# A change to a kernel

A Trainium2 kernel in raw Bass. Each change is traced through the code before it is run; then its result is given, and at the end why.

## The inputs

The reference program's inputs, by name, type and shape:

~~~text
x: float32 [2, 512, 512]
ctx_768: float32 [2, 8192, 384]
L0_xattn_Wq: float32 [512, 512]
L0_xattn_bq: float32 [512]
L0_xattn_Wk: float32 [384, 512]
L0_xattn_bk: float32 [512]
L0_xattn_Wv: float32 [384, 512]
L0_xattn_bv: float32 [512]
L0_xattn_W1: float32 [512, 1024]
L0_xattn_b1: float32 [1024]
L0_xattn_W2: float32 [1024, 512]
L0_xattn_b2: float32 [512]
L0_attn_ln1_g: float32 [512]
L0_attn_ln1_b: float32 [512]
L0_attn_ln2_g: float32 [512]
L0_attn_ln2_b: float32 [512]
L0_attn_rms_w: float32 [512]
L0_attn_in_proj_w: float32 [512, 1024]
L0_attn_conv_w: float32 [512, 4]
L0_attn_conv_b: float32 [512]
L0_attn_x_proj_w: float32 [512, 96]
L0_attn_dt_proj_w: float32 [64, 512]
L0_attn_dt_proj_b: float32 [512]
L0_attn_A_log: float32 [512, 16]
L0_attn_D_param: float32 [512]
L0_attn_out_proj_w: float32 [512, 512]
L0_attn_ffn_w1: float32 [512, 2048]
L0_attn_ffn_b1: float32 [2048]
L0_attn_ffn_w2: float32 [2048, 512]
L0_attn_ffn_b2: float32 [512]
L0_ffn_W_fc: float32 [2048, 512]
L0_ffn_b_fc: float32 [2048]
L0_ffn_A_fc: float32 [16, 512]
L0_ffn_B_fc: float32 [2048, 16]
L0_ffn_W_proj: float32 [512, 2048]
L0_ffn_b_proj: float32 [512]
L0_ffn_A_proj: float32 [16, 2048]
L0_ffn_B_proj: float32 [512, 16]
~~~

## The kernel

This version passes the check below. Parts that the changes do not touch are left out, as marked.

~~~python
from contextlib import ExitStack
import numpy as np
import concourse.bass as bass
from concourse import mybir
P = 128
F32 = mybir.dt.float32
F32R = mybir.dt.float32r
ALU = mybir.AluOpType
ACT = mybir.ActivationFunctionType
AX = mybir.AxisListType
NB = 2
NTOK = 512
# ... lines 13 to 17 left out
KC = CD // P
NH = 16
HD = D // NH
HG = P // HD
NG = NH // HG
CH = 1024
NCH = SEQ // CH
MT = CH // P
# ... lines 26 to 45 left out
UPG = HG * MT
# ... lines 47 to 59 left out
SIDE_UNITS = [("K", 0), ("V", 0), ("K", 1), ("V", 1)]
SIDE_AHEAD = 2
# ... lines 62 to 64 left out
TERMS = 3 * KC
VM = 2
PIECES = {"K": TERMS, "V": VM * TERMS}
# ... lines 68 to 74 left out
BURSTS = NGT * MT // BURST
ADDS = MT - 2
# ... lines 77 to 79 left out
SUM_BURST = MT // BURST
# ... lines 81 to 84 left out
def lead_in():
    side = [(kind, g, i) for kind, g in (("K", 0), ("K", 1), ("V", 0), ("V", 1)) for i in range(2)] + [("K", 2, 0)]
# ... lines 87 to 90 left out
    pieces = [(x, n) for x in side[4:7] for n in range(PIECES["V"])]
    share = -(-len(pieces) // (first - 2 - 2 * TERMS))
    for n, x in enumerate(work):
        order.append((x, None))
        if n % 2 == 0 and n // 2 < KD * KD:
            order.append((("Q", n // 2 // KD), range(n // 2 % KD, n // 2 % KD + 1)))
        if n < 2 * TERMS:
            order.append((side[2 + n // TERMS], range(n % TERMS, n % TERMS + 1)))
        elif n < first - 2:
            here = pieces[(n - 2 * TERMS) * share:(n - 2 * TERMS + 1) * share]
            for x in side[4:7]:
                mine = [m for y, m in here if y == x]
                if mine:
                    order.append((x, range(mine[0], mine[-1] + 1)))
        elif n < first - 2 + TERMS:
            r = n - first + 2
            order.append((side[7], range(r * VM, (r + 1) * VM)))
            order.append((side[8], range(r, r + 1)))
    return side, work, order
def work_at(i):
    u, items = i + SB_AHEAD, []
    if u + A_AHEAD < NGT * HG * A_UNITS:
        items.append(("A", u + A_AHEAD))
    if u % UPG == M_STEP and u // UPG + 1 < NGT:
        items.append(("M", u // UPG + 1))
    g, r = divmod(i - T_LAG, UPG)
    if 0 <= g < NGT and r == 0:
        items.append(("T", g))
    if 0 <= g < NGT and r == D_LAG and g % NG == NG - 1:
        items.append(("D", g // NG))
    return items
def side_at(i):
    n, r = divmod(i + SB_AHEAD + SIDE_EARLY, SIDE_SPAN)
    g, n = divmod(n, len(SIDE_UNITS))
    if g + SIDE_AHEAD < NGT and r < SIDE_STEPS:
        return (SIDE_UNITS[n][0], g + SIDE_AHEAD, SIDE_UNITS[n][1]), PIECES_AT[SIDE_UNITS[n][0]][r]
    return None
def last_piece(x, pieces):
    return x[0] != "Q" and pieces[-1] == PIECES[x[0]] - 1
def high_at(i):
    u = i + SB_AHEAD
    c, half = u // (NG * UPG) + 1, HIGH_AT.get(u % (NG * UPG))
    return [(c, half, f) for f in range(KC)] if half is not None and c < NB * NCH else []
def low_at(g, n):
    c = g // NG + 1
    if (g % NG, n) in LOW_AT and c < NB * NCH:
        return c, LOW_AT[g % NG, n]
    return None
LEAD_SIDE, LEAD_WORK, LEAD_IN = lead_in()
LEAD_PIECES = [(x, range(PIECES[x[0]])) for x in (("V", SIDE_AHEAD, 0), ("K", SIDE_AHEAD, 1))]
WORK_POS, SIDE_POS = {}, {}
for _x in LEAD_WORK + [x for i in range(STEPS) for x in work_at(i)]:
    WORK_POS[_x] = len(WORK_POS)
for _x in LEAD_SIDE + [(k, g, i) for g in range(SIDE_AHEAD, NGT) for k, i in SIDE_UNITS]:
    if _x not in SIDE_POS:
        SIDE_POS[_x] = len(SIDE_POS)
WORK_N, SIDE_N = len(WORK_POS), len(SIDE_POS)
assert WORK_N % WORK_BANKS == 0
# ... lines 149 to 154 stand in the diff
BEFORE_IN_BANK, _seen = {}, {}
# ... lines 156 to 161 stand in the diff
S_PER = NS // S_STEP
S_ALL = KD * S_PER
PAIRS = NB * S_ALL
EXP_LEAD = 3
XW2_1 = 0
NORM_1 = (2, 4, 6, 8, 9)
DIAG_1 = 9
TURN_1 = NORM_1[NT]
XZ_1 = TURN_1 + 2
CONV_1 = XZ_1 + KD
DBC_1 = CONV_1 + KD + 1
Z_1 = (DBC_1 - 1, DBC_1 + 1, DBC_1 + 2, DBC_1 + 3)
DT_1 = DBC_1 + 4
DELTA_1 = S_ALL - 2
GATE_0 = {S_ALL - 1: (0, 1, 2), S_ALL: (3,)}
GATE_1 = PAIRS - 2
MIX_0 = S_ALL
LN2_0 = MIX_0 + 1
TURN_2 = LN2_0 + NT // 2
FFN1_0 = TURN_2 + 1
FFN2_0 = FFN1_0 + F2 // P
MIX_AT = PAIRS - FFN2_0 + 2
AHEAD_1 = 4
W_HI = 7
RING = 4
PIECE = 4
PIECES_1 = F2 // P // PIECE
PER_BATCH = 2 * PIECES_1
def stage(b, name):
    n = {"ln_q_T": NT, "q": KD, "att_T": NT, "xw1": F1 // P, "xw2": NT, "rms_T": NT, "xz": 2 * KD, "dbc": 1,
         "dt": KD, "conv": KD, "ssm": KD, "mix_out": NT, "ln2_T": NT, "ffn1": F2 // P, "ffn2": NT, "ln3_T": NT, "lora1": 1,
         "fc": F2 // P, "lora2": 1, "proj": NT}[name]
    return [(b, name, i) for i in range(n)]
ALL_BANKS = tuple(range(8))
LOW, HIGH = ALL_BANKS[:4], ALL_BANKS[4:]
SEGMENTS = [
    ((2, 3, 4, 5), stage(0, "ln_q_T") + stage(0, "q") + stage(1, "ln_q_T") + stage(1, "q")),
    ((7, 2, 3, 4), stage(0, "att_T") + stage(0, "xw1")),
    (ALL_BANKS, stage(1, "att_T") + stage(0, "xw2")
     + stage(1, "xw1")[:AHEAD_1] + stage(0, "rms_T") + stage(0, "xz")[:6] + stage(0, "dbc") + stage(0, "dt")
     + stage(0, "xz")[6:] + stage(1, "xw1")[AHEAD_1:]),
    (LOW, stage(1, "xw2") + stage(1, "rms_T") + stage(1, "xz")[:KD] + stage(1, "conv") + stage(1, "xz")[KD:KD + 1]
     + stage(1, "dbc") + stage(1, "xz")[KD + 1:] + stage(1, "dt")
     + stage(0, "mix_out") + stage(0, "ln2_T") + stage(0, "ffn1") + stage(0, "ffn2")),
    (HIGH, stage(0, "ssm") + stage(1, "ssm") + stage(1, "mix_out") + stage(1, "ln2_T")),
    (HIGH + LOW, stage(1, "ffn1")[:8] + stage(0, "ln3_T") + stage(1, "ffn1")[8:] + stage(0, "lora1")
     + stage(1, "ffn2") + stage(0, "fc") + stage(0, "lora2") + stage(0, "proj")[:3] + stage(1, "ln3_T")
     + stage(0, "proj")[3:] + stage(1, "lora1") + stage(1, "fc") + stage(1, "lora2") + stage(1, "proj"))]
UNIT_BANK, UNIT_NTH, READY_AT = {}, {}, {}
_used, _signalled = [0] * 8, [0] * 8
for _banks, _units in SEGMENTS:
    for _n, _x in enumerate(_units):
        _k = _banks[_n % len(_banks)]
        UNIT_BANK[_x], UNIT_NTH[_x] = _k, _used[_k]
        _used[_k] += 1
        if _x[1] != "ssm":
            _signalled[_k] += 1
            READY_AT[_x] = _signalled[_k]
K = 1024
def emit(nc, t_in, out):
    with ExitStack() as ctx:
        def sem(name):
            return ctx.enter_context(nc.semaphore(name))
        def sb(name, shape, dt=F32, c=ctx):
            return c.enter_context(nc.sbuf_tensor(name, shape, dt))
        q_rows = nc.dram_tensor("q_rows", (2, P, KD, NTOK), F32, kind="Internal").ap()
        wk_rows = nc.dram_tensor("wk_rows", (NG, P, 2, KC, P), F32, kind="Internal").ap()
        o_rows = nc.dram_tensor("o_rows", (NB, P, NH * NT, HE), F32, kind="Internal").ap()
        bc_rows = nc.dram_tensor("bc_rows", (NB, 2, NS * NTOK), F32, kind="Internal").ap()
        s_ident = sem("s_ident")
        s_eps = sem("s_eps")
        s_negA = sem("s_negA")
        s_mhalf = sem("s_mhalf")
        s_small = sem("s_small")
        s_qw = [[sem(f"s_qw{i}{j}") for j in range(Q_PARTS)] for i in range(2)]
        s_absmax = sem("s_absmax")
        s_allmax = sem("s_allmax")
        s_quant = sem("s_quant")
        s_hsplit = sem("s_hsplit")
        s_wk = sem("s_wk")
        s_wv = sem("s_wv")
        s_whi = sem("s_whi")
        s_wlo = sem("s_wlo")
        s_wsave = sem("s_wsave")
        s_wkg = sem("s_wkg")
        s_ones2 = sem("s_ones2")
        s_chi = [sem(f"s_chi{i}") for i in range(2)]
        s_clo = [sem(f"s_clo{i}") for i in range(2)]
        s_vch = sem("s_vch")
        s_pre = sem("s_pre")
        s_bar = sem("s_bar")
        s_x = sem("s_x")
        s_wq = sem("s_wq")
        s_var = [sem(f"s_var{b}") for b in range(NB)]
        s_std = [sem(f"s_std{b}") for b in range(NB)]
        s_ready = [sem(f"s_ready{i}") for i in range(8)]
        s_free = [sem(f"s_free{i}") for i in range(8)]
        s_norm = [sem(f"s_norm{b}") for b in range(NB)]
        s_qsplit = sem("s_qsplit")
        s_qs = [sem(f"s_qs{g}") for g in range(NG)]
        s_qsave = sem("s_qsave")
        s_qload = sem("s_qload")
        s_osave = sem("s_osave")
        s_oload = [sem(f"s_oload{b}") for b in range(NB)]
        s_reset = sem("s_reset")
        s_ones = sem("s_ones")
        s_sel = sem("s_sel")
        s_zero = sem("s_zero")
        s_ctx = [sem(f"s_ctx{i}") for i in range(2)]
        s_work = sem("s_work")
        s_wfree = sem("s_wfree")
# ... lines 273 to 278 stand in the diff
        s_kept = sem("s_kept")
        s_seed = sem("s_seed")
        s_lowest = sem("s_lowest")
        s_dm = sem("s_dm")
        s_mrow = [sem(f"s_mrow{g}") for g in range(NG)]
        s_alpha = sem("s_alpha")
        s_resc = sem("s_resc")
        s_ot = sem("s_ot")
        s_dt = sem("s_dt")
        s_xr = [sem(f"s_xr{b}") for b in range(NB)]
        s_sb = sem("s_sb")
        s_exp = sem("s_exp")
        s_pv = sem("s_pv")
        s_sum = sem("s_sum")
        s_tail = sem("s_tail")
        s_den = sem("s_den")
        s_w = {n: sem(f"s_w_{n}") for n in ("bv", "w1", "w2", "m1b", "in", "outp", "m2s", "m3b", "row", "lora")}
        s_ring = [sem(f"s_ring{i}") for i in range(RING)]
        s_piece = sem("s_piece")
        s_lsplit = sem("s_lsplit")
        s_diag = sem("s_diag")
        s_hr = sem("s_hr")
        s_shift = sem("s_shift")
        s_rhi = sem("s_rhi")
        s_rlo = sem("s_rlo")
        s_row = sem("s_row")
        s_xc = sem("s_xc")
        s_conv = sem("s_conv")
        s_bcst = sem("s_bcst")
        s_bc = [sem(f"s_bc{i}") for i in range(2)]
        s_abs = sem("s_abs")
        s_ln = sem("s_ln")
        s_delta = sem("s_delta")
        s_dA = sem("s_dA")
        s_bx = sem("s_bx")
        s_scan = sem("s_scan")
        s_hc = sem("s_hc")
        s_ysum = sem("s_ysum")
        s_y = sem("s_y")
        s_fin_out = sem("s_fin_out")
        s_out = sem("s_out")
        ps = ctx.enter_context(nc.psum_tensor("ps", [P, 8, 512], F32))
        ident = sb("ident", [P, P])
        sel = sb("sel", [P, NG, HD])
        cols = sb("cols", [P, 96])
        stats = [sb(f"stats{b}", [P, NT, 6]) for b in range(NB)]
        mv = [sb(f"mv{b}", [P, NT, 2]) for b in range(NB)]
        std = [sb(f"std{b}", [P, NT]) for b in range(NB)]
        msq = [sb(f"msq{b}", [P, NT]) for b in range(NB)]
        negA = sb("negA", [P, KD, NS])
        qstat = sb("qstat", [P, 2, 4])
        qmax = sb("qmax", [P, Q_PARTS])
        warm = sb("warm", [P, 1])
        COL = {}
# ... lines 333 to 340 left out
        def bank(w):
            return ps[:, UNIT_BANK[w], :]
# ... lines 343 to 364 left out
        V = sb("V", [P, 2, MT, 2 * HG * HD], c=att)
# ... lines 366 to 389 left out
        def pair(name, at, shape, dt=F32):
            return [place(f"{name}{b}", at + 8 * K * b, shape, dt) for b in range(NB)]
        x_res = pair("x_res", 0, [P, NT, D])
        tn = pair("tn", 16 * K, [P, NT, D])
        dx = pair("dx", 16 * K, [P, KD, NTOK])
        tTl = pair("tTl", 16 * K, [P, KD, NTOK], F32R)
        tT = pair("tT", 32 * K, [P, KD, NTOK])
        hr = pair("hr", 32 * K, [P, NT, D])
        delta = pair("delta", 32 * K, [P, KD, NTOK])
        tTh = pair("tTh", 32 * K, [P, KD, NTOK], F32R)
        xa = pair("xa", 48 * K, [P, NT, D])
# ... lines 401 to 469 left out
        def piece_used(eng, n):
# ... lines 471 to 473 left out
            elif p < PER_BATCH - 1:
# ... lines 475 to 479 left out
        def work_bank(x):
            return ps[:, WORK_POS[x] % WORK_BANKS, :]
        def side_count(x):
            return SIDE_POS[x] + 1
        def side_freed(eng, x):
            eng.wait_ge({"K": s_kfree, "V": s_vfree}[x[0]], FREED[x])
# ... lines 486 to 496 left out
        def _(sp):
# ... lines 498 to 515 left out
            def next_queries(g):
                sp.wait_ge(s_sb, UPG * (NGB - NG + g + 1))
                for j in range(HG):
                    hi, lo = (q_rows[a, j * HD:(j + 1) * HD, g, :] for a in range(2))
                    for r, src in enumerate((hi, hi, lo)):
# ... lines 521 to 525 left out
            def stack_keys(g, i):
                part = slice(i * CH // 2, (i + 1) * CH // 2)
                for j in range(HG):
                    hi = KH[j * HD:(j + 1) * HD, part].bitcast(F32)
                    lo = KL[j * HD:(j + 1) * HD, part].bitcast(F32)
                    for r, src in enumerate((hi, lo, hi)):
                        sp.dma_start(ks[r * HD:(r + 1) * HD, keys_of(g, j), part].bitcast(F32), src
                                     ).then_inc(s_ks[i][j], 16)
            def max_rows(g):
                sp.wait_ge(s_wfree, work_count(("M", g)) + WORK_BANKS)
                for r, src in enumerate((Th, Tl)):
# ... lines 537 to 542 left out
            for g in range(NG):
                unit_emptied(sp, (0, "q", g))
                for j in range(HG // 2 if g < 2 else HG):
                    hi = QH[j * HD:(j + 1) * HD, g, :].bitcast(F32)
                    lo = QL[j * HD:(j + 1) * HD, g, :].bitcast(F32)
                    for r, src in enumerate((hi, hi, lo)):
# ... lines 549 to 556 left out
            for a, src in enumerate((QH, QL)):
                sp.dma_start(q_rows[a], src[:].bitcast(F32)).then_inc(s_qsave, 16)
            sp.wait_ge(s_wlo, 1)
            for a, src in enumerate((Wkh, Wkl)):
# ... lines 561 to 569 left out
            def first_of_rest():
                sp.wait_ge(s_side, side_count(("V", NGT - 1, 1)))
# ... lines 572 to 580 left out
            for g in range(NGT):
# ... lines 582 to 584 left out
                if g + SIDE_AHEAD + 1 < NGT:
                    sp.wait_ge(s_side, side_count(("K", g + SIDE_AHEAD, 1)))
# ... lines 587 to 596 left out
                if g % NG == 0 and more:
                    sp.wait_ge(s_side, side_count(("K", g + 3, 0)))
                    load_context(g // NG + 1, 0)
                if g % NG == 1 and more:
                    sp.wait_ge(s_side, side_count(("V", g + 2, 1)))
# ... lines 602 to 664 left out
            def load_integers(i, dst, parts):
# ... lines 666 to 669 left out
                for at, part in enumerate(parts):
                    sp.dma_start(dst[:, at * n:(at + 1) * n].rearrange("p (k n) -> p k n", k=k),
                                 src[:, part * k:(part + 1) * k, :]).then_inc(s_qw[i][part], 16)
# ... lines 673 to 696 left out
        def _(pool):
# ... lines 698 to 721 left out
            def low_context(c, i):
                part = slice(i * CH // 2, (i + 1) * CH // 2)
                pool.wait_ge(s_chi[i], (c + 1) * KC)
                pool.tensor_tensor(cTl[:, :, part], cT[:, :, part], cTh[:, :, part].bitcast(F32),
# ... lines 726 to 746 left out
            for g in range(NGT):
# ... lines 748 to 751 left out
                for n in range(adds):
                    if low_at(g, n):
                        low_context(*low_at(g, n))
                    tile = g * MT + n + 1
# ... lines 756 to 761 left out
                if g < NGT - 1:
                    pool.wait_ge(s_exp, HG * (g + 1) * MT)
                    pool.dma_start(acc, pf[:, (g * MT + MT - 1) % P_SLOTS, :], accum_op=ALU.add
# ... lines 765 to 778 left out
        def _(dve):
# ... lines 780 to 846 left out
                if b > 0:
                    dve.wait_ge(s_qs[g], 16 * 3 * HG)
                dve.tensor_scalar(QH[:, g, :], bank(w), col("bq", g), None, ALU.add
                                  ).then_inc(s_qsplit, 1)
                dve.wait_ge(s_qsplit, b * NG + (g + 1))
                dve.scalar_tensor_tensor(QL[:, g, :], bank(w), col("bq", g), QH[:, g, :].bitcast(F32),
                                         ALU.add, ALU.subtract).then_inc(s_free[UNIT_BANK[w]], 1)
            def low_context(c, i, f):
                part = slice(i * CH // 2, (i + 1) * CH // 2)
                dve.wait_ge(s_chi[i], c * KC + f + 1)
                dve.tensor_tensor(cTl[:, f, part], cT[:, f, part], cTh[:, f, part].bitcast(F32),
                                  ALU.subtract).then_inc(s_clo[i], 1)
            def low_weights(n, lo, whole, hi):
                dve.wait_ge(s_whi, n + 1)
                dve.tensor_tensor(lo[:], whole[:], hi[:].bitcast(F32), ALU.subtract).then_inc(s_wlo, 1)
            normalised(0)
            low_weights(0, Wkl, Wk, Wkh)
            for f in range(KC):
                low_context(0, 0, f)
            turned(0, "ln_q_T", xqT)
            for f in range(KC):
                low_context(0, 1, f)
            def low_keys(x):
                dve.wait_ge(s_kvh, FREED[x])
                part = slice(x[2] * 512, (x[2] + 1) * 512)
                dve.scalar_tensor_tensor(KL[:, part], ps[:, side_bank(x), :], col("bk", x[1] % NG),
                                         KH[:, part].bitcast(F32), ALU.add, ALU.subtract
                                         ).then_inc(s_kfree, 1)
            for x in LEAD_SIDE[:2]:
                low_keys(x)
            normalised(1)
            queries(0, 0)
            low_weights(1, Wvl, Wv, Wvh)
            def empty(x):
                dve.wait_ge(s_work, work_count(x))
                src = work_bank(x)
                if x[0] == "A":
                    of, n = divmod(x[1], HG * A_UNITS)
                    dve.tensor_reduce(pm[:, of % 2, n // BLK, n % BLK:n % BLK + 1], src, AX.X, ALU.max
                                      ).then_inc(s_wfree, 1)
                    if n == HG * A_UNITS - 1:
                        new_max(x, of)
                elif x[0] == "M":
                    rows = src[0:HG * NT, 0:P]
                    dve.tensor_copy(Th[:], rows).then_inc(s_mhalf, 1)
                    dve.wait_ge(s_mhalf, x[1] + 1)
                    dve.tensor_tensor(Tl[:], rows, Th[:].bitcast(F32), ALU.subtract
                                      ).then_inc(s_wfree, 1)
                elif x[0] == "T":
                    g = x[1] % NG
                    dve.wait_ge(s_resc, x[1] + 1)
                    o = Oacc[:, g * HG * NT:(g + 1) * HG * NT, 0:HD].rearrange("p (j t) e -> p j t e", j=HG)
                    parts = src.rearrange("p (t j d) -> p j t d", t=NT, j=HG)
                    dve.tensor_tensor(o, o, parts, ALU.add).then_inc(s_wfree, 1)
                else:
                    o = Oacc[:, :, HD].rearrange("p (g j t) -> p g j t", g=NG, j=HG)
                    parts = src.rearrange("p (t j d) -> p d j t", t=NT, j=HG)[:, 0:NG, :, :]
                    dve.tensor_tensor(o, o, parts, ALU.add).then_inc(s_wfree, 1)
            def new_max(x, of):
                dve.wait_ge(s_wfree, work_count(x) + WORK_BANKS)
                if of > 0:
                    dve.wait_ge(s_seed, of)
                dve.tensor_reduce(mn[:], pm[:, of % 2], AX.X, ALU.max).then_inc(s_fin, 1)
            def attended(b):
                dve.wait_ge(s_oload[b], 16)
                link(dve.reciprocal(rden[:].unsqueeze(2), oin[b][:, :, HD:HE]))
                if b == 0:
                    dve.wait_ge(s_w["bv"], 16)
                for t in range(NT):
                    o = oin[b][:].rearrange("p (h t) e -> p h t e", t=NT)[:, :, t, 0:HD]
                    r = rden[:].rearrange("p (h t) -> p h t", t=NT)[:, :, t:t + 1]
                    link(dve.tensor_tensor(tn[b][:, t, :].rearrange("p (h d) -> p h d", h=NH), o,
                                           r.broadcast_to([P, NH, HD]), ALU.mult))
                    dve.tensor_tensor(tn[b][:, t, :], tn[b][:, t, :], bv[:], ALU.add).then_inc(s_norm[b], 1)
            for nth, (x, pieces) in enumerate(LEAD_IN):
                if nth == 2:
                    for g in range(1, KD):
                        queries(0, g)
                    unit_emptied(dve, (0, "q", KD - 1))
                    turned(1, "ln_q_T", xqT)
                if pieces is None:
                    empty(x)
                elif x[0] == "Q":
                    if pieces[-1] == KD - 1:
                        queries(1, x[1])
                elif x[0] == "K" and x[1] > 0 and last_piece(x, pieces):
                    low_keys(x)
            for i in range(STEPS):
                if i == ATTENDED:
                    dve.wait_ge(s_sb, UPG * (NGT - 1))
                    attended(0)
                if i == TURNED:
                    dve.wait_ge(s_side, side_count(("V", NGT - 1, 1)))
                    turned(0, "att_T", tT[0])
                x_low = side_ends(i - 1)
                for x in work_at(i):
                    empty(x)
                if x_low and x_low[0] == "K":
                    low_keys(x_low)
            arrive(dve)
            all_arrived(dve)
            var_of = {}
            def spread_of_normal(b, t):
                root = std[b][:, t:t + 1]
                dve.tensor_scalar(msq[b][:, t:t + 1], mv[b][:, t, 1:2], root, root, ALU.mult, ALU.mult
                                  ).then_inc(s_var[b], 1)
                roots[b] += 1
                return roots[b]
            def scaled_normal(b, t, n):
                root = std[b][:, t:t + 1]
                dve.wait_ge(s_std[b], n)
                link(dve.reciprocal(root, root))
                link(dve.scalar_tensor_tensor(hr[b][:, t, :], xa[b][:, t, :], root, m1b[:, 1, :], ALU.mult, ALU.mult))
                link(dve.tensor_tensor(hr[b][:, t, :], hr[b][:, t, :], m1b[:, 2, :], ALU.add))
            def half_norm(b, h):
                k, second = divmod(h, 2)
                if not second:
                    if k < NT:
                        w = (b, "xw2", k)
                        unit_ready(dve, w)
                        empties(dve.tensor_tensor(x_res[b][:, k, :], x_res[b][:, k, :], bank(w), ALU.add), w)
                        var_of[b, k, "x"] = spread_of(b, k, x_res[b])
                    if k > 0:
                        scaled_normal(b, k - 1, var_of[b, k - 1, "xa"])
                        var_of[b, k - 1, "hr"] = spread_of(b, k - 1, hr[b], rms=True)
                else:
                    if k < NT:
                        normalise(b, k, var_of[b, k, "x"], x_res[b], xa[b])
                        var_of[b, k, "xa"] = spread_of_normal(b, k)
                    if k > 0:
                        normalise(b, k - 1, var_of[b, k - 1, "hr"], hr[b], tn[b], m1b[:, 3, :], rms=True,
                                  signal=s_norm[b])
            def with_bias(b):
                dve.wait_ge(s_xr[b], 16)
                for t in range(NT):
                    last = dve.tensor_tensor(x_res[b][:, t, :], x_res[b][:, t, :], m1b[:, 0, :], ALU.add)
                link(last)
            def add_norm(b):
                for t in range(NT):
                    last = dve.tensor_tensor(xa[b][:, t, :], xa[b][:, t, :], hr[b][:, t, :], ALU.add)
                last.then_inc(s_hr, 1)
                dve.wait_ge(s_hr, b + 1)
            def conv(b, f):
                w = (b, "xz", f)
                unit_ready(dve, w)
                empties(dve.tensor_copy(xip[:, f, TAPS:TAPS + NTOK], bank(w)), w)
                link(dve.tensor_scalar(xc[b][:, f, :], xip[:, f, 1:1 + NTOK], col("conv_w", f * TAPS),
                                       col("conv_b", f), ALU.mult, ALU.add))
                for j in range(1, TAPS):
                    last = dve.scalar_tensor_tensor(xc[b][:, f, :], xip[:, f, 1 + j:1 + j + NTOK],
                                                    col("conv_w", f * TAPS + j), xc[b][:, f, :],
                                                    ALU.mult, ALU.add)
# ... lines 999 to 1130 left out
            def largest(i, srcs):
                n = KD * F2 // Q_PARTS
                for part in range(Q_PARTS):
                    src, at = srcs[part * len(srcs) // Q_PARTS], part % (Q_PARTS // len(srcs))
                    dve.wait_ge(s_qw[i][part], 16)
                    last = dve.tensor_reduce(qmax[:, part:part + 1], src[:, at * n:(at + 1) * n], AX.X,
# ... lines 1137 to 1196 left out
            def split_turned(b):
# ... lines 1198 to 1202 left out
                for t in range(NT):
                    w = (b, "ln2_T", t)
                    part = slice(t * P, (t + 1) * P)
                    empties(dve.tensor_tensor(tTl[b][:, :, part], bank(w).rearrange("p (k n) -> p k n", k=KD),
                                              tTh[b][:, :, part].bitcast(F32), ALU.subtract), w)
# ... lines 1208 to 1234 left out
            lora_rows(0, "lora1", 0)
            largest(1, wB)
            integers(1, wB, qB)
            fed(1)
            for f in range(F2 // P):
                split_hid(0, f)
            unit_ready(dve, (0, "fc", F2 // P - 1))
            lora_rows(0, "lora2", 1)
            third_norm(1)
            dve.wait_ge(s_w["row"], 32)
            for t in range(NT - 1):
                finished(0, t)
            halved(1)
            finished(0, NT - 1)
            lora_rows(1, "lora1", 0)
            for f in range(F2 // P):
                split_hid(1, f)
            lora_rows(1, "lora2", 1)
            for t in range(NT):
                finished(1, t)
        @block.scalar
        def _(act):
            act.wait_ge(s_small, 32)
            act.activation(negA[:], negA[:], ACT.Exp).then_inc(s_negA, 1)
            act.wait_ge(s_negA, 1)
            act.mul(negA[:], negA[:], -1.0).then_inc(s_negA, 1)
            act.wait_ge(s_negA, 2)
            roots = [0] * NB
            def root(b, t):
                roots[b] += 1
                act.wait_ge(s_var[b], roots[b])
                act.activation(std[b][:, t:t + 1], msq[b][:, t:t + 1], ACT.Sqrt, bias=col("eps")
                               ).then_inc(s_std[b], 1)
            act.wait_ge(s_eps, 1)
            def high_context(c, i, f):
                part = slice(i * CH // 2, (i + 1) * CH // 2)
                act.wait_ge(s_ctx[i], 16 * (c + 1))
                act.copy(cTh[:, f, part], cT[:, f, part]).then_inc(s_chi[i], 1)
            for t in range(NT):
                root(0, t)
            act.wait_ge(s_wk, 16)
            act.copy(Wkh[:], Wk[:]).then_inc(s_whi, 1)
            for i in range(2):
                for f in range(KC):
                    high_context(0, i, f)
            def shrink(of):
                act.wait_ge(s_dm, of + 1)
                if of > 1:
                    act.wait_ge(s_resc, of - 1)
                act.activation(al[:, of % 2, :], dm[:], ACT.Exp, scale=SCALE).then_inc(s_alpha, 1)
            def take_side(x):
                act.wait_ge(s_side, side_count(x))
                src = ps[:, side_bank(x), :]
                if x[0] == "K":
                    if x[1] > 0:
# ... lines 1290 to 1301 stand in the diff
                if j == 0 and tile >= P_SLOTS:
                    of, r = divmod(tile - P_SLOTS, MT)
                    act.wait_ge(s_pv, of * MT + (r + 1))
                    if r < MT - 1:
                        act.wait_ge(s_sum, of * ADDS + max(r, 1))
                    else:
                        act.wait_ge(s_tail, 16 * (of + 1))
                act.activation(pf[:, tile % P_SLOTS, j * NTOK:(j + 1) * NTOK], ps[:, S_BANK + u % S_BANKS, :],
                               ACT.Exp, scale=SCALE).then_inc(s_exp, 1)
            def take_out(of):
                act.wait_ge(s_pv, MT * (of + 1))
                act.copy(ot[:], ps[:, O_BANK, :]).then_inc(s_ot, 1)
            def take_sums(c):
                act.wait_ge(s_den, NG * (c + 1) + (c == NB * NCH - 1))
                act.copy(dt_[:], ps[:, DEN_BANK, :]).then_inc(s_dt, 1)
            for x in LEAD_SIDE[:2]:
                take_side(x)
            for t in range(NT):
                root(1, t)
            act.wait_ge(s_wv, 16)
            act.copy(Wvh[:], Wv[:]).then_inc(s_whi, 1)
            for g in range(2):
                unit_emptied(act, (0, "q", g))
                for j in range(HG // 2, HG):
                    hi = QH[j * HD:(j + 1) * HD, g, :].bitcast(F32)
                    lo = QL[j * HD:(j + 1) * HD, g, :].bitcast(F32)
                    for r, src in enumerate((hi, hi, lo)):
                        act.dma_start(qs[r * HD:(r + 1) * HD, g * HG + j, :].bitcast(F32), src
                                      ).then_inc(s_qs[g], 16)
            for nth, (x, pieces) in enumerate(LEAD_IN):
                if nth >= 2 and pieces is not None and last_piece(x, pieces):
                    take_side(x)
            shrink(0)
            act.wait_ge(s_qsave, 32)
            for u in range(SB_AHEAD):
                probabilities(u)
            take_side(LEAD_PIECES[0][0])
# ... lines 1339 to 1344 stand in the diff
                    high_context(*part)
                if i % UPG == 1 and 1 <= i // UPG <= NGT:
                    take_out(i // UPG - 1)
                if i % (NG * UPG) == BURST * HG * (SUM_BURST - MT // BURST + 1) + 1 and i // (NG * UPG) > 0:
                    take_sums(i // (NG * UPG) - 1)
                if i % UPG == SHRINK_STEP and i // UPG + 1 < NGT:
                    shrink(i // UPG + 1)
            arrive(act)
            def hidden(b, fs):
                for f in fs:
                    w = (b, "xw1", f)
                    unit_ready(act, w)
                    act.activation(xhid[:, f, :], bank(w), ACT.Relu, bias=col("b1", f)).then_inc(s_free[UNIT_BANK[w]], 1)
            def turned(b, stage, dst, tiles=range(NT)):
                for t in tiles:
                    w = (b, stage, t)
                    unit_ready(act, w)
                    act.copy(dst[:, :, t * P:(t + 1) * P], bank(w).rearrange("p (k n) -> p k n", k=KD)
                             ).then_inc(s_free[UNIT_BANK[w]], 1)
            def normal(b, t):
                act.wait_ge(s_shift, t + 1)
                act.activation(tn[b][:, t, :], xa[b][:, t, :], ACT.Identity, scale=std[b][:, t:t + 1],
                               bias=msq[b][:, t:t + 1]).then_inc(s_norm[b], 1)
            def turned_scaled(b):
                for t in range(NT):
                    w = (b, "ln2_T", t)
                    unit_ready(act, w)
                    for k in range(KD):
                        last = act.activation(tT[b][:, k, t * P:(t + 1) * P], bank(w)[:, k * P:(k + 1) * P],
                                              ACT.Identity, scale=col("ln2_g", k), bias=col("ln2_b", k))
                    last.then_inc(s_free[UNIT_BANK[w]], 1)
            def diagonals(f):
                if f == 0:
                    unit_ready(act, (1, "xw2", NT - 1))
                for j in range(f * TAPS, (f + 1) * TAPS):
                    last = act.activation(diag[:, j, :], ident[:], ACT.Identity, scale=col("conv_w", j))
                last.then_inc(s_diag, 1)
            def inner(f):
                w = (1, "xz", f)
                unit_ready(act, w)
                act.copy(xip[:, f, TAPS:TAPS + NTOK], bank(w)).then_inc(s_free[UNIT_BANK[w]], 1)
            def take_conv(f):
                w = (1, "conv", f)
                unit_ready(act, w)
                act.activation(xc[1][:, f, :], bank(w), ACT.Silu, bias=col("conv_b", f)
                               ).then_inc(s_free[UNIT_BANK[w]], 1)
            def take_dbc(b):
                w = (b, "dbc", 0)
                unit_ready(act, w)
                act.wait_ge(s_bcst, b * 16)
                act.copy(dbc[:], bank(w)[0:RK + 2 * NS, :]).then_inc(s_free[UNIT_BANK[w]], 1)
            def half_roots(b, h):
                k, second = divmod(h, 2)
                if k < NT:
# ... lines 1399 to 1500 left out
            def high_weights(m):
# ... lines 1502 to 1505 left out
                act.copy(w_hi[:, m % W_HI, :, :], up_weights(ring, m)).then_inc(s_rhi, 1)
# ... lines 1507 to 1518 left out
            for f in range(F2 // P):
                gelu(0, f)
            for t in range(NT):
                root(1, t)
            for f in range(F2 // P):
                gelu(1, f)
        @block.tensor
        def _(pe):
            pe.wait_ge(s_ident, 2)
            pe.wait_ge(s_small, 32)
            def turn(b, stage, src, base):
                for t in range(NT):
                    w = (b, stage, t)
                    pe.wait_ge(s_norm[b], base + t + 1)
                    unit_free(pe, w)
                    for f in range(KD):
                        last = pe.transpose(bank(w)[:, f * P:(f + 1) * P], src[:, t, f * P:(f + 1) * P],
                                            ident[:])
                    last.then_inc(s_ready[UNIT_BANK[w]], 1)
            def turned(b, stage):
                unit_emptied(pe, (b, stage, NT - 1))
            def product(w, pairs):
                unit_free(pe, w)
                for i, (lhsT, rhs) in enumerate(pairs):
                    m = lhsT.free_size()
                    last = pe.matmul(bank(w)[0:m, 0:rhs.free_size()], lhsT, rhs, start=(i == 0),
                                     stop=(i == len(pairs) - 1))
                last.then_inc(s_ready[UNIT_BANK[w]], 1)
            def fill_side(x, pieces):
                dst = ps[:, side_bank(x), :]
                g, i = x[1] % NG, x[2]
                if pieces[0] == 0:
                    if BEFORE_IN_BANK[x]:
                        side_freed(pe, BEFORE_IN_BANK[x])
                    if x in LEAD_SIDE:
                        pe.wait_ge(s_wlo, 2 if x[0] == "V" else 1)
                    if x[0] == "K" and x[1] > SIDE_AHEAD:
                        pe.wait_ge(s_wkg, (x[1] - SIDE_AHEAD) * 16)
                for n in pieces:
                    m, n = divmod(n, TERMS)
                    f, term = divmod(n, 3)
                    if x[0] == "K":
                        if term == 0:
                            context_split(pe, x, f)
                        w = [a[:, f, g * P:(g + 1) * P] if x[1] <= SIDE_AHEAD else Wkg[:, n, f, :]
                             for n, a in enumerate((Wkh, Wkl))]
                        half = slice(i * CH // 2, (i + 1) * CH // 2)
                        last = pe.matmul(dst, w[term == 2], (cTh, cTl)[term == 1][:, f, half], start=(n == 0),
                                         stop=(n == TERMS - 1))
                    else:
                        if m == 0 and n == 0:
                            context_split(pe, x, KC - 1)
                        t = VM * (x[1] % 2 * 2 + i) + m
                        pair = slice(g // 2 * 2 * P, (g // 2 + 1) * 2 * P)
# ... lines 1573 to 1578 stand in the diff
                pe.wait_ge(s_wfree, work_count(x))
                dst = work_bank(x)
                if x[0] == "A":
                    of, n = divmod(x[1], HG * A_UNITS)
                    j, (t, i) = n // A_UNITS, divmod(n % A_UNITS, BLK)
                    h = of % NG * HG + j
                    if n % A_UNITS < BLK:
                        head_stacked(pe, of, i, j)
                    if n == 0:
                        pe.wait_ge(s_qs[of % NG], (of // NGB + 1) * (48 * HG))
                    last = pe.matmul(dst, qs[0:3 * HD, h, t * P:(t + 1) * P],
                                     ks[0:3 * HD, keys_of(of, j), i * 512:(i + 1) * 512], start=True, stop=True)
                elif x[0] == "M":
                    pe.wait_ge(s_fin, x[1] + 1)
                    last = pe.transpose(dst[0:HG * NT, 0:P], mn[:], ident[:])
                elif x[0] == "T":
                    pe.wait_ge(s_ot, x[1] + 1)
                    for t in range(NT):
                        last = pe.transpose(dst[:, t * P:(t + 1) * P], ot[:, t * P:(t + 1) * P], ident[:])
                else:
                    pe.wait_ge(s_dt, x[1] + 1)
                    for t in range(NT):
                        last = pe.transpose(dst[:, t * P:(t + 1) * P], dt_[:, t * P:(t + 1) * P], ident[:])
                last.then_inc(s_work, 1)
            def scores(u):
                g, n = divmod(u, UPG)
                m, j = divmod(n, HG)
                h = g % NG * HG + j
                if n == 0:
                    pe.wait_ge(s_mrow[g % NG], (g // NG + 1) * 32)
                if u >= S_BANKS:
                    pe.wait_ge(s_exp, (u - S_BANKS + 1))
                if u == UPG * (KS - 1):
                    pe.wait_ge(s_ones2, 16)
                pe.matmul(ps[:, S_BANK + u % S_BANKS, :], ks[0:SROWS, keys_of(g, j), m * P:(m + 1) * P],
                          qs[0:SROWS, h, :], start=True, stop=True).then_inc(s_sb, 1)
            def values(tile):
                g, m = divmod(tile, MT)
                if m == 0 and g > 0:
                    pe.wait_ge(s_ot, g)
                if tile == 0:
                    side_freed(pe, LEAD_SIDE[-1])
                pe.wait_ge(s_exp, HG * (tile + 1))
                for j in range(HG):
                    at = (g % 2 * HG + j) * HD
                    last = pe.matmul(ps[j * HD:(j + 1) * HD, O_BANK, :], V[:, g // 2 % 2, m, at:at + HD],
                                     pf[:, tile % P_SLOTS, j * NTOK:(j + 1) * NTOK],
                                     start=(m == 0), stop=(m == MT - 1))
                last.then_inc(s_pv, 1)
            def sums(g):
                first = g % NG == 0
                if g == 0:
                    pe.wait_ge(s_sel, NG + 1)
                if first and g > 0:
# ... lines 1633 to 1637 left out
                for j in range(HG):
                    last = pe.matmul(ps[j * HD:(j + 1) * HD, DEN_BANK, :], sel[:, g % NG, :],
# ... lines 1640 to 1642 left out
            def last_sums():
                for tile in range(NGT * MT - MT + LAST_SUMMED, NGT * MT):
                    for j in range(HG):
                        last = pe.matmul(ps[j * HD:(j + 1) * HD, DEN_BANK, :], sel[:, NG - 1, :],
                                         pf[:, tile % P_SLOTS, j * NTOK:(j + 1) * NTOK], start=False,
                                         stop=(tile == NGT * MT - 1))
                last.then_inc(s_den, 1)
            def burst(n):
# ... lines 1651 to 1653 left out
                g, rest = divmod(n - SUM_BURST, MT // BURST)
# ... lines 1655 to 1667 left out
            for nth, (x, pieces) in enumerate(LEAD_IN):
# ... lines 1669 to 1679 left out
                elif x[0] == "Q":
# ... lines 1681 to 1688 left out
            for part in LEAD_PIECES:
                fill_side(*part)
            for i in range(STEPS):
                if i == TURNED:
                    side_freed(pe, ("V", NGT - 1, 1))
# ... lines 1694 to 1708 left out
                if side_at(i):
                    fill_side(*side_at(i))
# ... lines 1711 to 1796 left out
            def lora_down(b, stage, a, pairs):
                w = (b, stage, 0)
                unit_free(pe, w)
                for f in range(len(pairs)):
                    if stage == "lora2":
                        pe.wait_ge(s_hsplit, b * (F2 // P) + f + 1)
                    for i, x in enumerate(pairs[f]):
# ... lines 1804 to 1806 left out
            def with_lora(x, pairs, lora, before):
                unit_free(pe, x)
                for i, (lhsT, rhs) in enumerate(pairs):
# ... lines 1810 to 1939 left out
~~~

## The check

Each version is built for the chip and then run in the instruction-level simulator with its race detector on. The run must end, and the outputs must be finite and agree with the reference within bounds. A version can fail by a data race, a semaphore race, a deadlock, NaN or inf, wrong values, a read of memory that it has not written, or a refusal by the build. The simulator fills memory that was never written with NaN and refuses most reads of bytes that still belong to an earlier tile. The race detector takes semaphore waits and drains, with what follows from them, as order. Queue order serves between TensorE's matmuls and transposes, except in the row-tile case below; on another engine it does not order a compute instruction's write after an earlier compute instruction's read, whatever the distance. It also counts as data races, when nothing orders them, two engines on one PSUM bank and 32-partition quadrant, reads included; two matmuls from different row tiles of one tiling mode into one bank and quadrant; and two Pool instructions in which different Q7 cores both read or both write the same 16 partitions, the cores being counted from each operand's start partition. A wait on an engine's compute instruction covers its earlier compute instructions. Most reads of SBUF or PSUM bytes last written under another tensor's name are refused, padding included.

## Change 1, to the kernel above

~~~diff
--- before.py
+++ after.py
@@ -149,6 +149,9 @@
 def side_bank(x):
     n = SIDE_POS[x]
     return (O_BANK, SIDE_BANK)[n % 2] if n < len(LEAD_SIDE) else SIDE_BANK
+def half_done(i):
+    part = side_at(i)
+    return part[0] if part and part[0] in HALVED and TERMS - 1 in part[1] else None
 def side_ends(i):
     part = side_at(i)
     return part[0] if part and last_piece(*part) else None
@@ -156,6 +159,8 @@
 for _x in SIDE_POS:
     BEFORE_IN_BANK[_x] = _seen.get(side_bank(_x))
     _seen[side_bank(_x)] = _x
+LEAD_UNITS = LEAD_SIDE + [x for x, _ in LEAD_PIECES]
+HALVED = {x: n + 1 for n, x in enumerate(y for y in SIDE_POS if y[0] == "V" and y not in LEAD_UNITS)}
 FREED = {x: sum(y[0] == x[0] for y in list(SIDE_POS)[:n + 1]) for x, n in SIDE_POS.items()}
 S_STEP = 2
 S_SLOTS = 4
@@ -273,6 +278,7 @@
         s_side = sem("s_side")
         s_kfree = sem("s_kfree")
         s_vfree = sem("s_vfree")
+        s_vhalf = sem("s_vhalf")
         s_kvh = sem("s_kvh")
         s_ks = [[sem(f"s_ks{i}{j}") for j in range(HG)] for i in range(2)]
         s_fin = sem("s_fin")
@@ -1290,12 +1296,20 @@
                         half_stacked(act, x[1] - 1, x[2])
                     act.activation(KH[:, x[2] * 512:(x[2] + 1) * 512], src, ACT.Identity,
                                    bias=col("bk", x[1] % NG)).then_inc(s_kvh, 1)
+                elif x in HALVED:
+                    take_values(x, VM - 1).then_inc(s_vfree, 1)
                 else:
                     pair, q = x[1] // 2, x[1] % 2 * 2 + x[2]
-                    if pair >= 2:
-                        act.wait_ge(s_pv, MT * (2 * pair - 3) + (q + 1) * VM)
                     act.copy(V[:, pair % 2, q * VM:(q + 1) * VM, :].rearrange("p m d -> p (m d)"), src
                              ).then_inc(s_vfree, 1)
+            def take_values(x, m):
+                pair, q = x[1] // 2, x[1] % 2 * 2 + x[2]
+                if pair >= 2:
+                    act.wait_ge(s_pv, MT * (2 * pair - 3) + q * VM + m + 1)
+                return act.copy(V[:, pair % 2, q * VM + m, :], ps[:, side_bank(x), m * 2 * P:(m + 1) * 2 * P])
+            def take_first_values(x):
+                act.wait_ge(s_vhalf, HALVED[x])
+                take_values(x, 0)
             def probabilities(u):
                 act.wait_ge(s_sb, (u + 1))
                 tile, j = divmod(u, HG)
@@ -1339,6 +1353,8 @@
             for i in range(STEPS):
                 if side_ends(i - 1):
                     take_side(side_ends(i - 1))
+                if half_done(i - 1):
+                    take_first_values(half_done(i - 1))
                 if i + SB_AHEAD < UNITS:
                     probabilities(i + SB_AHEAD)
                 for part in high_at(i):
@@ -1573,6 +1589,8 @@
                         last = pe.matmul(dst[:, m * 2 * P:(m + 1) * 2 * P],
                                          (cTh, cTl)[term == 2][:, f, t * P:(t + 1) * P],
                                          (Wvh, Wvl)[term == 1][:, f, pair], start=(n == 0), stop=(n == TERMS - 1))
+                        if x in HALVED and m == 0 and n == TERMS - 1:
+                            last.then_inc(s_vhalf, 1)
                 if last_piece(x, pieces):
                     last.then_inc(s_side, 1)
             def fill(x):
~~~

### Trace

1. The diff, hunk by hunk.
- `half_done(i)`: returns the V unit whose pieces at step i contain `TERMS - 1`. Host-side only.
- `LEAD_UNITS`, `HALVED`: number the V units that are not filled in the lead, from 1.
- `s_vhalf`: a new semaphore.
- `take_side`: a unit in `HALVED` copies only half m = 1 and increments `s_vfree`. The other V units keep the whole copy, without the `s_pv` wait.
- `take_values`, `take_first_values`: ACT reads `ps[:, side_bank(x), m*256:(m+1)*256]` and writes `V[:, pair % 2, q*VM+m, :]`.
- ACT main loop: after the `take_side` of step i-1, `take_first_values(half_done(i - 1))`.
- PE `fill_side`: the last matmul of half m = 0 increments `s_vhalf`.

2. Numbering. `SIDE_POS` holds nine lead units, and for g >= 2 the order K0, V0, K1, V1. The V units in `LEAD_SIDE` are those of g = 0 and 1. `LEAD_PIECES` adds ("V",2,0). So `HALVED` begins with ("V",2,1) -> 1, ("V",3,0) -> 2, ("V",3,1) -> 3. PE fills in that order through `side_at`, and each unit gives one increment at `m == 0 and n == TERMS - 1`. The ACT wait `act.wait_ge(s_vhalf, HALVED[x])` therefore matches one for one. All increments come from PE in order, and matmuls complete in program order. The counts close.

3. Can the whole copy do without its `s_pv` wait? Units left for that branch have g = 0, 1 or 2, so `pair` = 0 or 1, below 2. The removed wait was never taken for them. Closed.

4. V slot reuse. For ("V",4,0): pair 2, q = 0, m = 0. The wait is `MT * (2*2 - 3) + 0 + 0 + 1` = 9, so tile 8, the first tile of group 1, has been read. Slot `V[:, 0, 0, :]` was used by group 0 at tile 0 and by group 1 at tile 8. For m = 1 the wait is 10, tile 9, reading slot index 1. The old wait was 10 for both halves. For q = 3, m = 1 it is 8 + 6 + 1 + 1 = 16, the last tile of group 1. Each half waits for exactly its last reader. Closed.

5. Are the readers of V covered? No semaphore is attached to the first-half copy. `.then_inc(s_vfree, 1)` sits on the later m = 1 copy on the same engine, and a wait on an engine's compute instruction covers its earlier compute instructions. The first copy is issued at the step after the half; the second is issued in `take_side`. If both fall in the same step, `take_side(side_ends(i - 1))` comes first in the loop and the first copy would follow its own `s_vfree`. That needs `PIECES_AT["V"]` to put piece `TERMS - 1` and piece `2*TERMS - 1` into one step; `PIECES_AT` is left out, so nothing rests on this.

6. Operands. ACT reads PSUM, 256 fp32 columns, and writes `V[:, slot, n, :]`, whose last dim is `2 * HG * HD` = 256 columns (HG = 4, HD = 32: `KD` = 4 tiles of 128 in D = 512, 16 heads). The shapes agree: [128, 256] on both sides. `take_values` returns the instruction, so `.then_inc` is valid. `last.then_inc(s_vhalf, 1)` and the `s_side` increment never land on one matmul, since the first needs m = 0 and the second m = 1. Legal.

7. What is PE doing in the bank while ACT reads the first half? PE writes
`last = pe.matmul(dst[:, m * 2 * P:(m + 1) * 2 * P], ...)` with `dst = ps[:, side_bank(x), :]`.
Half m = 0 is columns 0-255 and half m = 1 is columns 256-511 of the same 2 KiB bank (512 fp32). `t * P:(t + 1) * P` gives 128 stationary columns, so both halves write all four quadrants. The ACT copy reads all 128 partitions of that bank, again all four quadrants. Different columns do not help: the Trainium skill's PSUM page says that two engines on one bank and quadrant collide even at disjoint columns, reads included.

8. Does anything order the ACT read against the m = 1 matmuls? On the PE side, `fill_side` on a V unit waits only when `pieces[0] == 0` (`side_freed`, `s_wlo`) and in `context_split` at m = 0, n = 0. Between piece `TERMS - 1` and piece `TERMS` there is no wait, and none on ACT's first copy. Either piece `TERMS` follows at once in the same step, or it comes with `fill_side(*side_at(i))` of a following step.

9. Could an unrelated wait separate them? In ACT's step i, the first copy stands after `probabilities(i - 1 + SB_AHEAD)` and before `probabilities(i + SB_AHEAD)`. To order a PE matmul after the copy, PE must have waited for `s_exp >= i + SB_AHEAD + 1`. `scores(u)` waits `s_exp >= u - S_BANKS + 1`, so only `scores(i + SB_AHEAD + S_BANKS)` provides it. If PE's loop keeps ACT's numbering, with scores of unit i + SB_AHEAD at step i, that is S_BANKS steps later. `values(tile)` waits `HG * (tile + 1)`; `take_out` at `i % UPG == 1` shows that the values of a group finish around step 32(g+1), where that wait is for about i exps, behind i + SB_AHEAD. The loop lines in between are left out, but the printed waits do not reach the copy in time.

10. The other direction: could the m = 1 matmuls all be done before the copy? ACT would need `s_side`, an `s_sb` from scores issued after the last piece, or another signal that follows that piece. The copy waits only for `s_vhalf`, and its earlier `s_sb` wait is for unit i - 1 + SB_AHEAD, issued about step i - 1. For a V unit spread over several steps, pieces of step i and later are issued after that. An example with `TERMS` = 6 and two pieces a step (illustrative): pieces 4, 5 at step i-1, then pieces 6, 7 at step i, 8, 9 at i+1, 10, 11 at i+2. ACT's copy runs in step i beside pieces 6 and 7. This recurs for every unit of `HALVED`, from ("V",2,1) to the last.

11. Before the change, `take_side` waited `act.wait_ge(s_side, side_count(x))`, raised at the last piece, and the next unit in the bank waited for `side_freed`. That pair kept the bank with one engine at a time; the half copy gives it up. Nothing else fails earlier: the values read in the first half are complete, and no wait is unmeetable, since `s_vhalf` is raised without dependence on the copy.

12. Weighing. The counts, V slots and shapes hold. The ACT read of the first half and PE's writes of the second half in `SIDE_BANK`, all quadrants, are unordered by any printed wait. This first arises at ("V",2,1), early in the main loop. The forecast is a data race of the PSUM bank kind. The residual chance is that omitted PE lines hold a wait which happens to separate them.

Verdict before the run: it fails with a data race (chance of passing: 4 in 100).

### Result

The version failed with a data race.

~~~text
PsumBankConflict: PSUM bank conflict (core 0): Activation READ(ps) and the earlier PE WRITE(ps) both use PSUM bank 7, partitions 0-31, and nothing orders them: the earlier instruction is PE instruction #284 and engine Activation is only synchronized with PE instructions through #279.
Prior Instruction I-19404 :  PE Matmult out=[dt.float32@ps_set+3840:[[4096, 128], [1, 256]]] in=[dt.float32r@Wvh_set+256:[[1536, 128], [1, 256]], dt.float32r@cTl_set+384:[[3072, 128], [1, 128]]] start_tensor_calc=False stop_tensor_calc=False tile_size=(128, 128) tile_position=(0, 0) 
Current Instruction I-11256 : ACT TensorCopy wait:S[s_vhalf]>=1 out=[dt.float32@V_set+2560:[[4096, 128], [1, 256]]] in=[dt.float32@ps_set+3584:[[4096, 128], [1, 256]]] 
~~~

## Trying a fix

Steps 7, 8 and 10 found it: Activation's `s_vhalf` copy reads bank 7 from 3584 while PE #284 writes its other half at 3840, and Activation knows PE only through #279. PE must await that copy before piece `TERMS`.

~~~diff
--- before.py
+++ after.py
@@ -280,4 +280,5 @@
         s_vfree = sem("s_vfree")
         s_vhalf = sem("s_vhalf")
+        s_vtaken = sem("s_vtaken")
         s_kvh = sem("s_kvh")
         s_ks = [[sem(f"s_ks{i}{j}") for j in range(HG)] for i in range(2)]
@@ -1310,5 +1311,5 @@
             def take_first_values(x):
                 act.wait_ge(s_vhalf, HALVED[x])
-                take_values(x, 0)
+                take_values(x, 0).then_inc(s_vtaken, 1)
             def probabilities(u):
                 act.wait_ge(s_sb, (u + 1))
@@ -1585,4 +1586,6 @@
                         if m == 0 and n == 0:
                             context_split(pe, x, KC - 1)
+                        if x in HALVED and m == 1 and n == 0:
+                            pe.wait_ge(s_vtaken, HALVED[x])
                         t = VM * (x[1] % 2 * 2 + i) + m
                         pair = slice(g // 2 * 2 * P, (g // 2 + 1) * 2 * P)
~~~

`s_vhalf` orders the first half before the copy, and `s_vtaken` orders the copy before the second half; both count by `HALVED`, one increment per unit. The new risk is a deadlock: PE now waits for Activation's next loop step, whose earlier `s_pv`, `s_dm` or `s_sb` waits might need PE work issued after `fill_side`. The gap from #279 to #284 makes a step boundary between the halves likely, so that risk looks moderate. Chance of passing: 83 in 100.

The patched version passed the check.

The pass confirms that `s_vtaken`, raised by the first copy and awaited before piece `TERMS`, together with `s_vhalf` orders the bank on both sides of that copy without a deadlock; the patched version was not run on a chip. It cures the fault. The early first-half copy stays; given up is the overlap of that copy with PE's m = 1 matmuls, which was the fault itself. PE also holds back its later instructions while it waits. The step boundary between the halves, called likely before the run, rests on left-out lines (`PIECES_AT` and PE's main loop); neither the gap from #279 to #284 nor the pass proves it.

## Why change 1 failed

The deciding rule, stated by the check, the message and the Trainium skill's PSUM page: two engines may not use one bank and quadrant unordered, even at disjoint columns, reads included.

The passing kernel was protected by `act.wait_ge(s_side, side_count(x))` before the whole copy, and by `side_freed` before the next fill.

On a chip (not run) harm is possible too: if the accesses overlap, the skill gives `PSUM_COLLISION`, status 1004 and wrong data for the reader.

The trace in hindsight. The forecast was right, by the right cause. Steps 7 and 8 decided it. Step 9 says too much with "must have waited for `s_exp`": a PE wait on another ACT signal raised after the copy, such as `s_ot` from `take_out`, would order PE behind it too. Step 10's "The copy waits only for `s_vhalf`" holds for ("V",2,1), whose `pair` is 1; from `pair` 2 on `take_values` also waits for `s_pv`, so the claim that the race recurs for every unit of `HALVED` is not shown. Step 10's `TERMS` = 6 was marked illustrative; the message's `cTl` row of 3072 over `CH` = 1024 gives `KC` = 3, so `TERMS` = 9 and a V unit has 18 pieces. Steps 5, 9 and 10 touched left-out lines (`PIECES_AT`, PE's main loop). The failing run settles the doubt of step 12 that such a line might order the pair, and its `s_vhalf` count of 1 confirms ("V",2,1) as the first unit hit. The patched version passed, so the run showed no second fault behind this one.

To carry over. When a change drains part of a PSUM bank early, check that every access of another engine to that bank and quadrant is ordered before or after the drain. Disjoint columns and finished values in the drained part do not make it safe.
